# A change to a kernel

A Trainium2 kernel in raw Bass. Each change is traced through the code before it is run; then its result is given, and at the end why.

## The inputs

From the reference program:

~~~python
kernel_name = 'mk_decoder_postln_d4_seqx_r8_9e5bbc'
~~~

The reference program's inputs, by name, type and shape:

~~~text
x: float32 [4, 256, 256]
ctx_2048: float32 [4, 256, 256]
itok_BxS_13_99985: int32 [4, 256]
L0_attn_norm_scale: float32 [256]
L0_attn_split_scale: float32 [256]
L0_attn_Wq: float32 [256, 256]
L0_attn_Wk: float32 [128, 256]
L0_attn_Wv: float32 [128, 256]
L0_attn_Wo: float32 [256, 256]
L0_xattn_W_fc: float32 [256, 256]
L0_xattn_b_fc: float32 [256]
L0_xattn_W_q: float32 [256, 256]
L0_xattn_b_q: float32 [256]
L0_xattn_W_k: float32 [256, 256]
L0_xattn_b_k: float32 [256]
L0_xattn_W_v: float32 [256, 256, 1, 1]
L0_xattn_b_v: float32 [256]
L0_ffn_SU_ug: float32 [256]
L0_ffn_SU_dp: float32 [1024]
L0_ffn_Wscale_ug: float32 [2048]
L0_ffn_Wscale_dp: float32 [256]
L0_ffn_W_up: float32 [1024, 256]
L0_ffn_W_gate: float32 [1024, 256]
L0_ffn_W_down: float32 [256, 1024]
L1_attn_Wq: float32 [256, 256]
L1_attn_Wk: float32 [256, 256]
L1_attn_Wv: float32 [256, 256]
L1_attn_Wo: float32 [256, 256]
L1_xattn_Wh: float32 [2, 128, 128]
L1_xattn_wg_w: float32 [256, 256]
L1_xattn_wo_w: float32 [256, 256]
L1_xattn_gn_gamma: float32 [256]
L1_xattn_gn_beta: float32 [256]
L1_ffn_w1: float32 [1024, 256]
L1_ffn_b1: float32 [1024]
L1_ffn_w2: float32 [256, 1024]
L1_ffn_b2: float32 [256]
L2_attn_norm_w: float32 [256]
L2_attn_W_skip: float32 [256, 512]
L2_attn_W_in: float32 [256, 512]
L2_attn_conv_w: float32 [4, 1, 512]
L2_attn_conv_b: float32 [512]
L2_attn_W_delta_1: float32 [512, 128]
L2_attn_W_delta_2: float32 [128, 512]
L2_attn_b_delta_2: float32 [512]
L2_attn_W_B: float32 [512, 16]
L2_attn_W_C: float32 [512, 16]
L2_attn_A_log: float32 [512, 16]
L2_attn_W_D: float32 [512]
L2_attn_W_out: float32 [512, 256]
L2_xattn_Wq: float32 [256, 256]
L2_xattn_bq: float32 [256]
L2_xattn_Wkv: float32 [256, 512]
L2_xattn_bkv: float32 [512]
L2_xattn_Wp: float32 [256, 256]
L2_xattn_bp: float32 [256]
L2_ffn_gate_w: float32 [8, 256]
L2_ffn_w_up: float32 [704, 256]
L2_ffn_w_gate: float32 [704, 256]
L2_ffn_w_down: float32 [256, 704]
L2_ffn_up_A: float32 [8, 16, 256]
L2_ffn_up_B: float32 [8, 704, 16]
L2_ffn_gate_A: float32 [8, 16, 256]
L2_ffn_gate_B: float32 [8, 704, 16]
L2_ffn_down_A: float32 [8, 16, 704]
L2_ffn_down_B: float32 [8, 256, 16]
L3_attn_W_qkv: float32 [256, 768]
L3_attn_b_qkv: float32 [768]
L3_attn_W_out: float32 [256, 256]
L3_attn_b_out: float32 [256]
L3_ffn_gate_weight: float32 [64, 256]
L3_ffn_w_gate: float32 [64, 256, 96]
L3_ffn_w_up: float32 [64, 256, 96]
L3_ffn_w_down: float32 [64, 96, 256]
~~~

## The kernel

This version passes the check below. Parts that the changes do not touch are left out, as marked.

~~~python
from contextlib import ExitStack
import math
import numpy as np
import concourse.bass as bass
from concourse import mybir
from concourse.alu_op_type import AluOpType as ALU
ACT = mybir.ActivationFunctionType
F32 = mybir.dt.float32
BF16 = mybir.dt.bfloat16
I32 = mybir.dt.int32
AX = mybir.AxisListType
P = 128
B, S, D = 4, 256, 256
T = B * S
TILES = T // P
DC = D // P
HALF = 512
# ... lines 18 to 21 left out
STAGES = range(0, 12)
# ... lines 23 to 94 left out
        rows = lambda w: w.reshape(P, -1)
# ... lines 96 to 124 left out
class Core:
    def __init__(self, nc, ctx):
        self.nc, self.ctx = nc, ctx
# ... lines 128 to 130 left out
    def sem(self, name):
        if name not in self.sems:
            self.sems[name] = self.nc.alloc_semaphore(name)
            self.base[name] = 0
        return self.sems[name]
# ... lines 136 to 150 left out
    def sb(self, ctx, name, shape, dt=F32):
        return ctx.enter_context(self.nc.sbuf_tensor(name, shape, dt))
def attention_rings(k, ctx, label, turned=3):
# ... lines 154 to 177 left out
        def _(act):
            if before is not None:
                before[1](act)
            for g in filter(by_scalar, range(n)):
                act.wait_ge(filled, f0 + g + 1)
                evacuate(g, k.bank(g % 8), nc.scalar, True).then_inc(by_act, 1)
            if on_act is not None:
                on_act(act)
        @block.vector
        def _(dve):
            if before is not None:
                before[2](dve)
            if on_dve is not None:
                on_dve(dve)
            for g in (g for g in range(n) if not by_scalar(g)):
                dve.wait_ge(filled, f0 + g + 1)
                evacuate(g, k.bank(g % 8), nc.vector, False).then_inc(by_dve, 1)
        if on_sync is not None:
            @block.sync
            def _(sp):
                on_sync(sp)
        if on_pool is not None:
            @block.gpsimd
            def _(pool):
                on_pool(pool)
# ... lines 203 to 223 left out
def features_out(w, xT, chunks=DC):
# ... lines 225 to 230 left out
def rows_out(w, xT, width, chunks=DC):
# ... lines 232 to 244 left out
def layernorm_in(k, label, products, extras=(), times=1.0, out_scale=None, rows=None, eps=1e-5, turned_out=None,
                 follow=None):
    nc = k.nc
    residual, store = rows is None, k.store if rows is None else None
    rows = k.X if residual else rows
    XT, R, stats, mv, var, rstd = k.XT, k.R, k.stats, k.mv, k.var, k.rstd
# ... lines 251 to 262 left out
    with nc.Block(label) as block:
# ... lines 264 to 296 left out
        def _(dve):
            for i in range(TILES + 2):
                r = R[:, i % 4, :]
                if 1 <= i <= TILES:
                    dve.wait_ge(stats_done, s0 + i)
                    nc.vector.bn_aggr(mv[:, i - 1, :], stats[:, (i - 1) % 2, :]).then_inc(combined, 1)
# ... lines 303 to 318 left out
                if 1 <= i <= TILES:
                    dve.wait_ge(combined, c0 + i)
                    nc.vector.tensor_scalar(var[:, i - 1:i], mv[:, i - 1, 1:2], eps, None, ALU.add).then_inc(var_ready, 1)
                if i >= 2:
                    j = i - 2
                    dve.wait_ge(rstd_ready, r0 + j + 1)
                    nc.vector.tensor_scalar(rows[:, j, :], R[:, j % 4, :], mv[:, j, 0:1], rstd[:, j:j + 1],
                                            ALU.subtract, ALU.mult).then_inc(norm_done, 1)
                if i < TILES:
                    dve.wait_ge(sum_taken, m0 + i + 1)
                    if i >= 2:
                        dve.wait_ge(combined, c0 + i - 1)
                    nc.vector.bn_stats(stats[:, i % 2, :], r).then_inc(stats_done, 1)
        @block.gpsimd
        def _(pool):
# ... lines 334 to 345 left out
            for i in range(TILES):
                pool.wait_ge(var_ready, v0 + i + 1)
                nc.gpsimd.tensor_tensor(rstd[:, i:i + 1], var[:, i:i + 1], k.minus_half[:, :],
                                        ALU.pow).then_inc(rstd_ready, 1)
# ... lines 350 to 352 left out
        def _(act):
            def take_follow(j):
                act.wait_ge(follow_done, j + 1)
                follow_out(j, k.bank(4 + j % 4)).then_inc(follow_taken, 1)
            for i in range(TILES):
                act.wait_ge(rows_turned, t0 + i + 1)
                turned_out(i, k.bank(4 + i % 4)).then_inc(turned_taken, 1)
                if i >= 1 and follow is not None:
                    take_follow(i - 1)
            if follow is not None:
                take_follow(TILES - 1)
        if store is not None:
            @block.sync
            def _(sp):
                for i in range(TILES):
                    sp.wait_ge(norm_done, n0 + i + 1)
                    sp.dma_start(store[i], rows[:, i, :]).then_inc(k.sem("stored"), 16)
                sp.wait_ge(k.sem("stored"), 16 * TILES)
# ... lines 371 to 373 left out
def attention(k, label, units, per_row, scores, values, ends, n_act=3, n_of=4, row_banks=1,
# ... lines 375 to 379 left out
        k.sem(s) for s in names)
# ... lines 381 to 390 left out
    with nc.Block(label) as block:
# ... lines 392 to 439 left out
        def _(dve):
            def end_row(row):
# ... lines 442 to 445 left out
                ends(dve, row, row_bank(row)).then_inc(row_done, 1)
            for i in range(units + 3):
                if i < units:
# ... lines 449 to 451 left out
                    nc.vector.tensor_reduce(mx[:, i % 4, :],
                                            k.bank(i % 3).rearrange("p (h t) -> p h t", h=2)[:, :, :chunks(i) * P],
                                            AX.X, ALU.max, negate=True).then_inc(mx_ready, 1)
# ... lines 455 to 501 left out
def head_sums_divided(k, heads, hd, out, first=0, slot=None):
    nc, slot = k.nc, slot or hd + 1
    def ends(dve, row, bank):
# ... lines 505 to 518 left out
        def _(act):
            for i in range(TILES // 2):
                last = nc.scalar.activation(dst[:, i, :], src[:, i, :], ACT.Square, accum_out=k.ssq[:, i:i + 1])
            last.then_inc(k.sem("half_squared"), 1)
            act.wait_ge(k.sem("factors_ready"), k.at("factors_ready") + 1)
            for i in range(TILES // 2):
                nc.scalar.activation(dst[:, i, :], src[:, i, :], ACT.Copy, scale=k.inv[:, i:i + 1])
        @block.vector
        def _(dve):
            for i in range(TILES // 2, TILES):
                last = nc.vector.tensor_tensor_reduce(
                    out=dst[:, i, :], in0=src[:, i, :], in1=src[:, i, :], scale=1.0, scalar=0.0,
                    op0=ALU.mult, op1=ALU.add, accum_out=k.ssq[:, i:i + 1])
            k.link(dve, "dve_step", last)
            dve.wait_ge(k.sem("half_squared"), k.at("half_squared") + 1)
            finish(dve)
            nc.vector.engine_nop().then_inc(k.sem("factors_ready"), 1)
            for i in range(TILES // 2, TILES):
                nc.vector.tensor_scalar(dst[:, i, :], src[:, i, :], k.inv[:, i:i + 1], None, ALU.mult)
        @block.gpsimd
        def _(pool):
            pool.wait_ge(k.sem("power_base"), k.at("power_base") + 1)
            nc.gpsimd.tensor_tensor(k.powered[:, :], k.inv[:, :], k.powers[:, :], ALU.pow)\
                .then_inc(k.sem("power_done"), 1)
# ... lines 543 to 549 left out
def l0_attn(k, w):
    nc, heads, hd = k.nc, 4, 64
    wq, wk, wv, wo = (w(n, DC) for n in ("wq", "wk", "wv", "wo"))
    norm, split = w("norm"), w("split")
# ... lines 554 to 604 left out
        def _(dve):
            steps(dve)
# ... lines 607 to 614 left out
        def _(pe):
            for g in range(n):
                if g >= 4:
                    pe.wait_ge(gated_ready, d0 + g - 3)
                for out_, lhsT, rhs, start, stop in products(g, k.bank(2 * (g % 4)), k.bank(2 * (g % 4) + 1)):
                    last = nc.tensor.matmul(out_, lhsT, rhs, start=start, stop=stop, skip_group_check=True)
                last.then_inc(ready, 1)
        @block.scalar
        def _(act):
            for g in range(n):
                act.wait_ge(ready, g0 + g + 1)
                if g >= 4:
                    act.wait_ge(gated_ready, d0 + g - 3)
                nc.scalar.activation(k.gated[:, g % 4, :], k.bank(2 * (g % 4)), ACT.Silu,
                                     scale=gate_scale(g)).then_inc(silu_ready, 1)
        @block.vector
        def _(dve):
            if first is not None:
                first(dve)
            for g in range(n):
                dve.wait_ge(silu_ready, s0 + g + 1)
                nc.vector.scalar_tensor_tensor(out(g), k.bank(2 * (g % 4) + 1), up_scale(g), k.gated[:, g % 4, :],
                                               ALU.mult, ALU.mult).then_inc(gated_ready, 1)
                if mask is not None:
                    dve.wait_ge(gated_ready, d0 + g + 1)
                    nc.vector.tensor_tensor(out(g), out(g), mask(g), ALU.mult)
        if on_sync is not None:
            @block.sync
            def _(sp):
                on_sync(sp)
# ... lines 645 to 654 left out
def attention16(k, label, q, kk, v1, out, mask=None):
# ... lines 656 to 661 left out
        k.sem(s) for s in names)
# ... lines 663 to 668 left out
    ends = head_sums_divided(k, heads, hd, out, slot=32)
# ... lines 670 to 680 left out
    with nc.Block(f"{label}_attention") as block:
# ... lines 682 to 745 left out
        def _(dve):
            def end_row(row):
# ... lines 748 to 750 left out
                ends(dve, row, row_bank(row)).then_inc(row_done, 1)
# ... lines 752 to 831 left out
def l0_ffn(k, w):
    nc, inter = k.nc, 1024
    chunks = inter // P
    wug, wd, had = w("wug", DC), w("wd", chunks), w("had")
# ... lines 836 to 885 left out
def l1_attn(k, w):
    nc = k.nc
    wqk, wv, wo = w("wqk", DC), w("wv", DC), w("wo", DC)
    with ExitStack() as ctx:
# ... lines 890 to 916 left out
        def ends(dve, b, bank):
# ... lines 918 to 991 left out
        def _(act):
            for i in range(TILES):
                ins = nc.scalar.activation(k.squares[:, :width], src[:, i, :], ACT.Square, accum_out=k.ssq[:, i:i + 1])
                if i + 1 < TILES:
                    k.link(act, "act_step", ins)
            ins.then_inc(squared, 1)
            for i in filter(by_act, range(TILES)):
                act.wait_ge(added, d0 + i + 1)
                nc.scalar.activation(qrows[:, i, :], k.wide[:, i % 2, :width], ACT.Copy, bias=-ROUND).then_inc(taken, 1)
# ... lines 1001 to 1029 left out
        def _(pool):
            pool.wait_ge(k.sem("power_base"), k.at("power_base") + 1)
            nc.gpsimd.tensor_tensor(k.powered[:, :], k.inv[:, :], k.powers[:, :], ALU.pow)\
                .then_inc(k.sem("power_done"), 1)
# ... lines 1034 to 1039 left out
def l1_ffn(k, w):
    nc, inter = k.nc, 1024
    chunks = inter // P
    w1, w2, b1, b2 = w("w1", DC), w("w2", chunks), w("b1"), w("b2")
    with ExitStack() as ctx:
# ... lines 1045 to 1055 left out
            def _(act):
                nc.scalar.activation(sign1[:, :, :], w1, ACT.Sign)
                nc.scalar.activation(sign2[:, :, :], w2, ACT.Sign)
            @block.vector
            def _(dve):
                for n, wn in enumerate((w1, w2)):
                    nc.vector.tensor_reduce(sums[:, n:n + 1], wn, AX.XY, ALU.add, apply_absolute_value=True)
# ... lines 1063 to 1065 left out
        def turn(q, qT, n_chunks):
            def products(g, bank):
                half_bank = bank.bitcast(BF16)
                blocks = [(g * 8 + n) for n in range(8)]
# ... lines 1070 to 1126 left out
def l3_xattn(k, w):
    nc, experts, per_expert = k.nc, 4, 12500 // 4
    with ExitStack() as ctx:
        k.gated = k.sb(ctx, "l3x_gated", [P, 4, HALF])
        own, ids = k.sb(ctx, "l3x_own", [P, experts, T]), k.sb(ctx, "l3x_ids", [P, T], I32)
# ... lines 1132 to 1148 left out
        with nc.Block("l3x_up") as block:
# ... lines 1150 to 1162 left out
            def _(act):
                for g in range(units):
                    act.wait_ge(filled, g + 1)
                    if g >= 4:
                        act.wait_ge(gated_ready, g - 3)
                    nc.scalar.activation(k.gated[:, g % 4, :], k.bank(g % 8), ACT.Silu).then_inc(silu_ready, 1)
            @block.vector
            def _(dve):
                choose(dve)
                for g in range(units):
                    e, rest = divmod(g, 4)
                    m, cols = half_of(rest)
                    dve.wait_ge(silu_ready, g + 1)
                    nc.vector.tensor_tensor(h[:, e, m, cols], k.bank(g % 8), k.gated[:, g % 4, :],
                                            ALU.mult).then_inc(gated_ready, 1)
            @block.gpsimd
            def _(pool):
                pool.wait_ge(k.sem("l3x_chosen"), 1)
                for g in range(units):
                    e, rest = divmod(g, 4)
                    m, cols = half_of(rest)
                    pool.wait_ge(gated_ready, g + 1)
                    nc.gpsimd.tensor_tensor(h[:, e, m, cols], h[:, e, m, cols], own[:, e, cols],
                                            ALU.mult).then_inc(masked, 1)
            @block.sync
            def _(sp):
                sp.dma_start(ids[:, :], k.token_ids).then_inc(ids_loaded, 16)
# ... lines 1190 to 1200 left out
def l2_attn(k, w):
# ... lines 1202 to 1204 left out
    norm, conv_b, bd2, dskip, pick = (w(n) for n in ("norm", "conv_b", "bd2", "dskip", "pick"))
    with ExitStack() as ctx:
# ... lines 1207 to 1279 left out
            def _(act):
                nc.scalar.activation(a_neg[:, :, :], alog, ACT.Exp)
                k.link(act, act_step, nc.scalar.activation(tmp, tmp, ACT.Exp, scale=-1.0))
                for c in range(chunks):
                    nc.scalar.activation(tmp[:, c, :], tmp[:, c, :], ACT.Ln, bias=1.0).then_inc(log_ready, 1)
                nc.scalar.activation(a_neg[:, :, :], a_neg[:, :, :], ACT.Copy, scale=-1.0)
            @block.vector
            def _(dve):
                for c in range(chunks):
                    dve.wait_ge(log_ready, c + 1)
                    k.link(dve, "dve_step", nc.vector.scalar_tensor_tensor(delta[:, c, :], delta[:, c, :], 0.0,
                                                                           tmp[:, c, :], ALU.max, ALU.add))
                    nc.vector.tensor_tensor(dx[:, c, :], delta[:, c, :], x[:, c, :], ALU.mult)
        names = ("b_spread", "c_spread", "b_copied", "c_copied", "driven", "decay_ready", "scanned",
                 "weighed_by_dve", "weighed_by_pool", "summed", "gated")
        b_spread, c_spread, b_copied, c_copied, driven, decay_ready, scanned, by_dve, by_pool, summed, gated = (
# ... lines 1296 to 1303 left out
        with nc.Block("l2_scan") as block:
            @block.tensor
            def _(pe):
# ... lines 1307 to 1319 left out
                def sums(i, c):
# ... lines 1321 to 1327 left out
                    nc.tensor.matmul(sum_bank(c), k.identity[:, :], drive[:, (4 * i + c) % 8, :], start=n == 0,
                                     stop=n == states - 1, skip_group_check=True).then_inc(summed, 1)
# ... lines 1330 to 1344 left out
            def _(pool):
                def drives(i):
                    pool.wait_ge(b_copied, i + 1)
                    half = steps[i][0]
                    for c in range(chunks):
                        if i >= 2:
                            pool.wait_ge(summed, 4 * i - 7 + c)
# ... lines 1352 to 1362 left out
            def _(act):
# ... lines 1364 to 1373 left out
                def decays(i, c):
# ... lines 1375 to 1377 left out
                    source = delta[:, c, half * HALF:(half + 1) * HALF].rearrange("p (b t) -> p b t", b=2)
# ... lines 1379 to 1392 left out
            def _(dve):
# ... lines 1394 to 1410 left out
                def gate_half(half):
                    cols = slice(half * HALF, (half + 1) * HALF)
                    for c in range(chunks):
                        dve.wait_ge(summed, 4 * (half + 1) * states - chunks + c + 1)
# ... lines 1415 to 1433 left out
def l2_xattn(k, w):
# ... lines 1435 to 1438 left out
    with ExitStack() as ctx:
# ... lines 1440 to 1559 left out
            def _(pool):
                for g in range(16):
                    pool.wait_ge(copied_by_act, g + 1)
                    rows = (kk if g < 8 else q)[:, g % 8, :]
                    nc.gpsimd.tensor_tensor(rows, rows, bk if g < 8 else bq, ALU.add).then_inc(biased, 1)
                pool.wait_ge(v_scale, 1)
                nc.gpsimd.tensor_tensor(vT[:, :, :], vT[:, :, :], v_inv[:, :].unsqueeze(2).broadcast_to([P, DC, T]),
                                        ALU.mult).then_inc(v_scaled, 1)
# ... lines 1568 to 1616 left out
        with nc.Block("l2x_attention") as block:
# ... lines 1618 to 1653 left out
            def _(dve):
                for i in range(units + lag - 1):
# ... lines 1656 to 1675 left out
                    if i >= lag and (i - lag + 2) % heads == 0:
# ... lines 1677 to 1681 left out
                        nc.vector.tensor_tensor(
                            o[:, tile, :].rearrange("p (h d) -> p h d", h=heads),
                            k.bank(7)[:, :D].rearrange("p (h d) -> p h d", h=heads),
                            k.recip[:, :].unsqueeze(2).broadcast_to([P, heads, hd]), ALU.mult).then_inc(row_done, 1)
# ... lines 1686 to 1712 left out
            def _(sp):
                for u in range(1, units, 2):
                    sp.wait_ge(rounded, u + 1)
                    if u >= 6:
                        sp.wait_ge(added, u - 5)
                    sp.dma_start(pT_of(u), whole[:, u % 4, :], transpose=True).then_inc(turned_into[u // 2 % 3], 16)
# ... lines 1719 to 1722 left out
def l2_ffn(k, w):
    nc, experts, rank, hidden = k.nc, 8, 16, 704
# ... lines 1725 to 1727 left out
    wd, ua, ga, da = w("wd", chunks), w("ua", DC), w("ga", DC), w("da", chunks)
    ub, gb, db, iota = (w(n) for n in ("ub", "gb", "db", "iota"))
    U32 = mybir.dt.uint32
    with ExitStack() as ctx:
        logits, top = k.sb(ctx, "l2f_logits", [P, TILES, experts]), k.sb(ctx, "l2f_top", [P, TILES, 8])
        index, index_f = k.sb(ctx, "l2f_index", [P, TILES, 8], U32), k.sb(ctx, "l2f_index_f", [P, TILES, 8])
        chosen = k.sb(ctx, "l2f_chosen", [P, 2, 2, B])
        by_seq = k.sb(ctx, "l2f_by_seq", [8, S])
        mx, total = k.sb(ctx, "l2f_mx", [8, 1]), k.sb(ctx, "l2f_total", [8, 1])
        weight = k.sb(ctx, "l2f_weight", [P, 2, 2, B])
# ... lines 1738 to 1743 left out
        silu = k.sb(ctx, "l2f_silu", [P, 2, 2, HALF])
# ... lines 1745 to 1763 left out
        with nc.Block("l2f_experts") as block:
# ... lines 1765 to 1851 left out
            def _(dve):
# ... lines 1853 to 1858 left out
                nc.vector.tensor_copy(chosen[:, 0, :, :], tops[:, 0, 0:2, :])
                nc.vector.tensor_copy(chosen[:, 1, :, :], tops[:, 1, 0:2, :]).then_inc(chosen_ready, 1)
                k.link(dve, "dve_step", nc.vector.engine_nop())
                k.link(dve, "dve_step", nc.vector.tensor_copy(index_f[:, :, :], index[:, :, :]))
                for r in range(2):
                    last = nc.vector.tensor_tensor(pick[:, r, :, :].rearrange("p i (e n) -> p i e n", n=rank),
                                                   iota.unsqueeze(1).unsqueeze(3)
                                                   .broadcast_to([P, TILES, experts, rank]),
                                                   index_f[:, :, r].unsqueeze(2).unsqueeze(3)
                                                   .broadcast_to([P, TILES, experts, rank]),
# ... lines 1869 to 1871 left out
                nc.vector.tensor_reduce(mx[:, :], k.bank(6)[:8, :S], AX.X, ALU.max, negate=True).then_inc(seq_max, 1)
# ... lines 1873 to 1876 left out
                nc.vector.tensor_copy(weight[:, :, :, :].rearrange("p h r b -> p (h r b)"),
# ... lines 1878 to 1893 left out
                for i in range(units + 1):
# ... lines 1895 to 1901 left out
                    if i >= 1:
# ... lines 1903 to 1916 left out
                        nc.vector.tensor_tensor(product[:rows, 0, ring, :], k.bank(first_pair(u) + 1)[:rows, :],
                                                silu[:rows, 0, ring, :], ALU.mult).then_inc(first_gated, 1)
                        dve.wait_ge(second_silu, u + 1)
                        dve.wait_ge(gate_added, u + 1)
                        nc.vector.tensor_tensor(product[:rows, 1, ring, :], silu[:rows, 1, ring, :],
# ... lines 1922 to 1935 left out
            def _(pool):
                for u in range(units):
                    m, rows, ring = u % chunks, rows_of[u % chunks], u % 2
                    pool.wait_ge(first_weighed, u + 1)
                    pool.wait_ge(second_weighed, u + 1)
                    nc.gpsimd.tensor_tensor(mixed[:rows, m, half_cols(u)], ch[:rows, 0, ring, :],
                                            ch[:rows, 1, ring, :], ALU.add).then_inc(mixed_added, 1)
            @block.scalar
            def _(act):
# ... lines 1945 to 1961 left out
                for i in range(1, units + 1):
# ... lines 1963 to 1974 left out
                    nc.scalar.activation(silu[:rows, 0, ring, :], k.bank(first_pair(u))[:rows, :],
# ... lines 1976 to 1979 left out
                    nc.scalar.activation(silu[:rows, 1, ring, :], t_up[:rows, ring, :],
                                         ACT.Silu).then_inc(second_silu, 1)
        def out_products(i, bank):
            tile = slice(i * P, (i + 1) * P)
            return ([(bank[:, :D], mixed[:rows_of[m], m, tile], wd[:rows_of[m], m, :], m == 0, False, False)
                     for m in range(chunks)] + [(bank[:, :D], down[:, tile], db, False, True, False)])
        layernorm_in(k, "l2f_out", out_products)
    k.done_with("l2f_")
def l3_ffn(k, w):
    nc, experts, inter, chosen = k.nc, 64, 96, 8
    blocks = experts - 1 + T * chosen // P
# ... lines 1991 to 1998 stand in the diff
        kept = sb("kept", [P, TILES, experts], BF16)
        earlier_bf, ones_bf = sb("earlier_bf", [P, P], BF16), sb("ones_bf", [P, P], BF16)
        n_blocks, ends, base = sb("n_blocks", [P, experts]), sb("ends", [P, experts]), sb("base", [P, experts])
        place1 = sb("place1", [P, TILES, experts])
        places1, places = sb("places1", [P, TILES, chosen]), sb("places", [P, TILES, chosen])
        place_ids = sb("place_ids", [P, TILES, chosen], I32)
        block = sb("block", [P, TILES, chosen])
        block16, slot16 = sb("block16", [P, TILES, chosen], F16), sb("slot16", [P, TILES, chosen], F16)
# ... lines 2007 to 2023 stand in the diff
        (max_ready, exp_ready, kept_ready, ranked, expert_ready, expert_turned, digits_ready, slot_ready, by_block,
         scaled_ready, listed, ones_ready, numbers_ready, counted) = (k.sem("l3f_" + n) for n in names)
        lowest = -3.0e38
        spread = lambda t: t.unsqueeze(2).broadcast_to([P, TILES, experts])
        one_hot = lambda digit, i: (digit[:, i, :].unsqueeze(1).broadcast_to([P, P, chosen]), numbers16[:, :, :])
        with nc.Block("l3f_route") as block_:
            @block_.vector
            def _(dve):
# ... lines 2032 to 2042 left out
                step(nc.vector.tensor_scalar(n_blocks[:, :], k.bank(1)[:, :experts], 1.0 / P, 0.5 - 0.5 / P,
                                             ALU.mult, ALU.add))
                step(nc.vector.tensor_scalar(n_blocks[:, :], n_blocks[:, :], ROUND, -ROUND, ALU.add, ALU.add))
                step(nc.vector.tensor_tensor_scan(ends[:, :], k.ones[:, :experts], n_blocks[:, :], 0.0,
                                                  ALU.mult, ALU.add))
                step(nc.vector.tensor_tensor(base[:, :], ends[:, :], n_blocks[:, :], ALU.subtract))
                dve.wait_ge(ranked, 1)
                step(nc.vector.scalar_tensor_tensor(
                    place1[:, :, :], base[:, :].unsqueeze(1).broadcast_to([P, TILES, experts]), float(P),
# ... lines 2052 to 2066 left out
                for i in range(TILES):
                    nc.vector.tensor_tensor(in_block[:, i, :, :], *one_hot(block16, i), ALU.is_equal).then_inc(by_block, 1)
                    nc.vector.tensor_tensor(in_slot[:, i, :, :], *one_hot(slot16, i), ALU.is_equal).then_inc(slot_ready, 1)
                    if i == 0:
                        step(nc.vector.tensor_scalar(tmp[:, 0, :], ends[:, :], token[:, 0:1], None, ALU.is_le))
                        step(nc.vector.tensor_reduce(expert[:, :], tmp[:, 0, :], AX.X, ALU.add))
                        step(nc.vector.tensor_scalar(unused[:, :], expert[:, :], float(experts), None, ALU.is_equal))
                        nc.vector.scalar_tensor_tensor(expert[:, :], unused[:, :], past_end, expert[:, :],
                                                       ALU.mult, ALU.add).then_inc(expert_ready, 1)
                    if i == 1:
# ... lines 2077 to 2082 stand in the diff
                nc.vector.scalar_tensor_tensor(token_ids[:, :], k.bank(2)[:, :P], -1.0, unused_token[:, :],
                                               ALU.add, ALU.add)
            @block_.scalar
            def _(act):
                act.wait_ge(max_ready, 1)
                for i in range(TILES):
                    nc.scalar.activation(p[:, i, :], k.logits[:, i, :], ACT.Exp, bias=mx[:, i:i + 1]).then_inc(exp_ready, 1)
                act.wait_ge(numbers_ready, 1)
                for i in range(TILES):
                    act.wait_ge(by_block, i + 1)
                    nc.scalar.activation(in_block[:, i, :, :], in_block[:, i, :, :], ACT.Copy,
                                         scale=token1[:, i:i + 1]).then_inc(scaled_ready, 1)
            @block_.gpsimd
            def _(pool):
                nc.gpsimd.memset(ones_bf[:, :], 1.0)
                nc.gpsimd.tensor_copy(earlier_bf[:, :], earlier).then_inc(ones_ready, 1)
                nc.gpsimd.tensor_copy(numbers16[:, :, :], numbers.unsqueeze(2).broadcast_to([P, P, chosen]))
                nc.gpsimd.tensor_scalar(token1[:, :], token, 1.0, None, ALU.add).then_inc(numbers_ready, 1)
            @block_.sync
            def _(sp):
                sp.dma_start(k.moe_rows.rearrange("(i p) d -> p i d", p=P), k.X[:, :, :]).then_inc(rows_stored, 16)
            @block_.tensor
            def _(pe):
                pe.wait_ge(ones_ready, 1)
                pe.wait_ge(kept_ready, 1)
                for i in range(TILES):
                    last = nc.tensor.matmul(k.bank(1)[:, :experts], ones_bf[:, :], kept[:, i, :], start=i == 0,
# ... lines 2110 to 2113 left out
                for i in range(TILES - 1):
                    last = nc.tensor.matmul(by_tile[:, i + 1:, :], ones_bf[:, :], kept[:, i, :].unsqueeze(1)
                                     .broadcast_to([P, TILES - 1 - i, experts]), start=False, stop=i == TILES - 2,
                                     skip_group_check=True)
                last.then_inc(ranked, 1)
                for i in range(TILES):
                    pe.wait_ge(slot_ready, i + 1)
                    pe.wait_ge(scaled_ready, i + 1)
                    for n in range(chosen):
                        last = nc.tensor.matmul(k.bank(2)[:, :P], in_slot[:, i, :, n], in_block[:, i, :, n],
                                                start=i == 0 and n == 0, stop=i == TILES - 1 and n == chosen - 1,
                                                skip_group_check=True)
                    if i == 0:
                        pe.wait_ge(expert_ready, 1)
# ... lines 2128 to 2154 stand in the diff
                        sp.wait_ge(down_done, b - w_ring + 1)
                    sp.dma_start(of_expert[:, b % w_ring, :], k.experts[e]).then_inc(loaded[b % w_ring], 16)
                    if b >= w_ring:
# ... lines 2158 to 2172 stand in the diff
                    pe.wait_ge(x_copied, b + 1)
                    if b >= 2:
                        pe.wait_ge(h_done, b - 1)
                    for n in range(2):
                        for c in range(DC):
                            last = nc.tensor.matmul(k.bank(2 + b % 2)[:inter, n * P:(n + 1) * P],
                                                    wgu[:, b % w_ring, c, n * inter:(n + 1) * inter], xT[:, b % 3, c, :],
                                                    start=c == 0, stop=c == DC - 1, skip_group_check=True)
                    last.then_inc(gates_done, 1)
                def down(b):
                    pe.wait_ge(h_done, b + 1)
                    if b >= 2:
                        pe.wait_ge(y_copied, b - 1)
                    nc.tensor.matmul(k.bank(4 + b % 2)[:, :D], h[:inter, b % 2, :], wd[:inter, b % w_ring, :],
                                     start=True, stop=True, skip_group_check=True).then_inc(down_done, 1)
# ... lines 2188 to 2190 left out
                for b in range(blocks):
                    if b + 2 < blocks:
                        turn(b + 2)
                    if b + 1 < blocks:
                        gates(b + 1)
                    down(b)
            @block_.scalar
            def _(act):
                for b in range(blocks + 1):
                    if b < blocks:
                        act.wait_ge(gates_done, b + 1)
                        if b >= 2:
                            act.wait_ge(h_done, b - 1)
                        nc.scalar.activation(silu[:inter, b % 2, :], k.bank(2 + b % 2)[:inter, :P],
                                             ACT.Silu).then_inc(silu_done, 1)
                    if b:
                        n = b - 1
                        act.wait_ge(down_done, n + 1)
                        if n >= y_ring:
                            act.wait_ge(y_stored[n % y_ring], 16 * (n // y_ring))
                        nc.scalar.activation(y_out[:, n % y_ring, :], k.bank(4 + n % 2)[:, :D],
                                             ACT.Copy).then_inc(y_copied, 1)
            @block_.vector
            def _(dve):
                step = lambda ins: k.link(dve, "dve_step", ins)
                def copy_x(b):
                    dve.wait_ge(x_turned, b + 1)
                    if b >= 3:
                        dve.wait_ge(gates_done, b - 2)
                    nc.vector.tensor_copy(xT[:, b % 3, :, :].rearrange("p c t -> p (c t)"),
                                          k.bank(b % 2)[:, :D]).then_inc(x_copied, 1)
                def normalise():
                    dve.wait_ge(exp_ready, TILES)
                    step(nc.vector.tensor_tensor(p[:, :, :], p[:, :, :], kept[:, :, :], ALU.mult))
                    step(nc.vector.tensor_reduce(total[:, :], p[:, :, :], AX.X, ALU.add))
                    step(nc.vector.reciprocal(total[:, :], total[:, :]))
                    step(nc.vector.tensor_tensor(p[:, :, :], p[:, :, :], spread(total[:, :]), ALU.mult))
                def weights_by_place(i):
                    step(nc.vector.tensor_tensor(tmp[:, :, :], place1[:, i, :].unsqueeze(1)
                                                 .broadcast_to([P, chosen, experts]),
                                                 places1[:, i, :].unsqueeze(2).broadcast_to([P, chosen, experts]),
                                                 ALU.is_equal))
                    step(nc.vector.tensor_tensor(tmp[:, :, :], tmp[:, :, :], p[:, i, :].unsqueeze(1)
                                                 .broadcast_to([P, chosen, experts]), ALU.mult))
                    step(nc.vector.tensor_reduce(weight[:, i, :], tmp[:, :, :], AX.X, ALU.add))
                copy_x(0)
                copy_x(1)
                for b in range(blocks):
                    if b + 2 < blocks:
                        copy_x(b + 2)
                    dve.wait_ge(silu_done, b + 1)
                    if b >= 2:
                        dve.wait_ge(down_done, b - 1)
                    nc.vector.tensor_tensor(h[:inter, b % 2, :], silu[:inter, b % 2, :],
                                            k.bank(2 + b % 2)[:inter, P:2 * P], ALU.mult).then_inc(h_done, 1)
                    if b == 8:
# ... lines 2247 to 2283 stand in the diff
                    nc.vector.bn_stats(k.stats[:, i % 2, :], y[:, i, :]).then_inc(stats_done, 1)
                    dve.wait_ge(stats_done, i + 1)
                    nc.vector.bn_aggr(k.mv[:, i, :], k.stats[:, i % 2, :]).then_inc(combined, 1)
                    dve.wait_ge(combined, i + 1)
                    nc.vector.tensor_scalar(k.var[:, i:i + 1], k.mv[:, i, 1:2], 1e-5, None, ALU.add).then_inc(var_ready, 1)
                def norm(i):
                    dve.wait_ge(rstd_ready, i + 1)
                    nc.vector.tensor_scalar(k.X[:, i, :], y[:, i, :], k.mv[:, i, 0:1], k.rstd[:, i:i + 1],
                                            ALU.subtract, ALU.mult).then_inc(normed, 1)
                for i in range(TILES):
                    for n in range(chosen):
# ... lines 2295 to 2312 stand in the diff
    with ExitStack() as ctx:
        k = Core(nc, ctx)
        k.experts = experts
        k.moe_rows = nc.dram_tensor("moe_rows", (T, D), F32, kind="Internal").ap()
        k.moe_out = nc.dram_tensor("moe_out", ((63 + T * 8 // P) * P, D), F32, kind="Internal").ap()
        sb = lambda name, shape, dt=F32: k.sb(ctx, name, shape, dt)
        k.psum = ctx.enter_context(nc.psum_tensor("psum", [P, 8, HALF], F32))
        k.bank = lambda i: k.psum[:, i, :]
        k.X, k.XT, k.ctxT = sb("X", [P, TILES, D]), sb("XT", [P, DC, T]), sb("ctxT", [P, DC, T])
        k.consts = sb("consts", [P, consts.shape[1]])
        k.identity, k.half_heads = k.consts[:, :P], k.consts[:, P:]
        k.R, k.stats = sb("R", [P, 4, D]), sb("stats", [P, 2, 6])
        k.mv, k.var, k.rstd = sb("mv", [P, TILES, 2]), sb("var", [P, TILES]), sb("rstd", [P, TILES])
        k.minus_half = sb("minus_half", [P, 1])
        k.logits = sb("logits", [P, TILES, 64])
        k.ssq, k.inv, k.powers, k.powered = (sb(n, [P, TILES]) for n in ("ssq", "inv", "powers", "powered"))
        k.mx, k.recip = sb("mx", [P, 4, 2]), sb("recip", [P, 16])
        k.token_ids = tokens
        k.identity_bf, k.ones = sb("identity_bf", [P, P], BF16), sb("ones", [P, P])
        widest = [max([packs[s].shape[1] for s in STAGES[n::2] if s in packs] + [1]) for n in range(2)]
        arena = [sb("arena0", [P, widest[0]]), sb("arena1", [P, widest[1]])]
        loaded = [k.sem("arena0_loaded"), k.sem("arena1_loaded")]
        loads = [0, 0]
        def load(eng, n):
            stage = STAGES[n]
            if stage not in packs:
# ... lines 2339 to 2343 left out
        with nc.Block("start") as block:
            @block.sync
            def _(sp):
                sp.dma_start(k.X[:, :, :], x).then_inc(first, 16)
                sp.dma_start(k.consts[:, :], consts).then_inc(first, 16)
                load(sp, 0)
                sp.dma_start(k.ctxT[:, :, :], ctxT).then_inc(later, 16)
                sp.wait_ge(first, 32)
            @block.vector
            def _(dve):
                nc.vector.memset(k.minus_half[:, :], -0.5)
                nc.vector.memset(k.ones[:, :], 1.0)
                dve.wait_ge(first, 32)
                nc.vector.tensor_copy(k.identity_bf[:, :], k.identity[:, :])
        for n, stage in enumerate(STAGES):
            with nc.Block(f"weights{stage}") as block:
                @block.sync
                def _(sp):
                    if n + 1 < len(STAGES):
                        load(sp, n + 1)
                    if stage in packs:
                        sp.wait_ge(loaded[n % 2], 16 * loads[n % 2])
                    if n == 1:
                        sp.wait_ge(later, 16)
            def w(name, chunks=None, stage=stage, n=n):
                at, width = layouts[stage][name]
                piece = arena[n % 2][:, at:at + width]
                return piece if chunks is None else piece.rearrange("p (c m) -> p c m", c=chunks)
            if n + 1 < len(STAGES):
                k.next_loaded = (loaded[(n + 1) % 2], 16 * loads[(n + 1) % 2])
                k.w_next = lambda name, chunks, w=w, n=n: w(name, chunks, STAGES[n + 1], n + 1)
            k.store = out.rearrange("b (i p) d -> (b i) p d", p=P) if n + 1 == len(STAGES) else None
            SUBLAYERS[stage](k, w)
def kernel(**inputs):
    import concourse.bacc as _bacc
    from concourse.bass_utils import run_bass_kernel_spmd as _run
    nc = _bacc.Bacc("TRN2", target_bir_lowering=False, num_devices=1)
    a = {name: np.asarray(v) for name, v in inputs.items()}
    rows = lambda v: v.reshape(T, D).reshape(TILES, P, D).transpose(1, 0, 2)
    cols = lambda v: v.reshape(T, D).T.reshape(DC, P, T).transpose(1, 0, 2)
    arrays = {"in_x": rows(a["x"]), "in_ctxT": cols(a["ctx_2048"]),
              "in_consts": np.concatenate([np.eye(P, dtype=np.float32), head_constants()], 1),
              "in_tokens": np.broadcast_to(a["itok_BxS_13_99985"].reshape(1, T), (P, T))}
    gu = np.stack([a["L3_ffn_w_gate"], a["L3_ffn_w_up"]]).reshape(2, 64, DC, P, 96)
    down = np.zeros((64, P, D), np.float32)
# ... lines 2389 to 2391 left out
    for stage in STAGES:
# ... lines 2393 to 2399 left out
    decoder(nc, layouts, ins["in_x"], ins["in_ctxT"], ins["in_consts"],
            ins["in_tokens"], {stage: ins[f"in_pack{stage}"] for stage in STAGES if layouts[stage]},
# ... lines 2402 to 2404 left out
~~~

## The check

Each version is built for the chip and then run in the instruction-level simulator with its race detector on. The run must end, and the outputs must be finite and agree with the reference within bounds. A version can fail by a data race, a semaphore race, a deadlock, NaN or inf, wrong values, a read of memory that it has not written, or a refusal by the build. The simulator fills memory that was never written with NaN and refuses most reads of bytes that still belong to an earlier tile.

## Change 1, to the kernel above

~~~diff
--- before.py
+++ after.py
@@ -1991,8 +1991,10 @@
     numbers, token_past, earlier = w("numbers"), w("token"), w("earlier")
     token, past_end = token_past[:, :TILES], token_past[:, TILES:]
     F16 = mybir.dt.float16
-    x_ring, w_ring, y_ring = 8, 6, 8
+    gathers = blocks + TILES * chosen
+    rows_kept, in_flight, w_ring, y_ring, settled = 64, 8, 6, 8, 5
     with ExitStack() as ctx:
+        route = ctx.enter_context(ExitStack())
         sb = lambda name, shape, dt=F32: k.sb(ctx, "l3f_" + name, shape, dt)
         p, top, tmp = sb("p", [P, TILES, experts]), sb("top", [P, TILES, 8]), sb("tmp", [P, chosen, experts])
         mx, total = sb("mx", [P, TILES]), sb("total", [P, TILES])
@@ -2007,17 +2009,12 @@
         numbers16, token1 = sb("numbers16", [P, P, chosen], F16), sb("token1", [P, TILES])
         unused_token = sb("unused_token", [P, P])
         unused = sb("unused", [P, 1])
-        in_block = sb("in_block", [P, TILES, P, chosen], F16)
-        in_slot = sb("in_slot", [P, TILES, P, chosen], F16)
         expert, experts_row = sb("expert", [P, 1]), sb("experts_row", [1, P], I32)
         token_ids = sb("token_ids", [P, P], I32)
         weight = sb("weight", [P, TILES, chosen])
-        rows, xT = sb("rows", [P, x_ring, D]), sb("xT", [P, 3, DC, P])
-        of_expert = sb("of_expert", [P, w_ring, DC * 2 * inter + D])
-        wgu = of_expert[:, :, :DC * 2 * inter].rearrange("p n (c f) -> p n c f", c=DC)
-        wd = of_expert[:, :, DC * 2 * inter:]
-        silu, h = sb("silu", [P, 2, P]), sb("h", [P, 2, P])
-        y_out, y = sb("y_out", [P, y_ring, D]), sb("y", [P, TILES, D])
+        used = sb("used", [1, 1], I32)
+        in_block = k.sb(route, "l3f_in_block", [P, TILES, P, chosen], F16)
+        in_slot = k.sb(route, "l3f_in_slot", [P, TILES, P, chosen], F16)
         rows_stored = k.sem("l3f_rows_stored")
         names = ("max", "exp", "kept", "ranked", "expert", "expert_turned", "block_ready", "slot_ready", "by_block",
                  "scaled", "listed", "ones_ready", "numbers_ready", "counted")
@@ -2077,6 +2074,7 @@
                         dve.wait_ge(expert_turned, 1)
                         nc.vector.tensor_copy(experts_row[:, :], k.bank(3)[:1, :P])
                         nc.vector.tensor_copy(place_ids[:, :, :], places[:, :, :])
+                        nc.vector.tensor_copy(used[:, :], ends[0:1, experts - 1:experts])
                 dve.wait_ge(listed, 1)
                 step(nc.vector.tensor_scalar(unused_token[:, :], k.bank(2)[:, :P], 0.0, token1[:, 0:1],
                                              ALU.is_equal, ALU.mult))
@@ -2128,27 +2126,58 @@
                         nc.tensor.matmul(k.bank(3)[:1, :P], expert[:, :], k.identity[:, :], start=True, stop=True,
                                          is_transpose=True, skip_group_check=True).then_inc(expert_turned, 1)
                 last.then_inc(listed, 1)
-        names = ("x_turned", "x_copied", "gates_done", "silu_done", "h_done", "down_done", "y_copied", "weighed")
-        x_turned, x_copied, gates_done, silu_done, h_done, down_done, y_copied, weighed = (
+        route.close()
+        rows, xT = sb("rows", [P, rows_kept, D]), sb("xT", [P, 3, DC, P])
+        of_expert = sb("of_expert", [P, w_ring, DC * 2 * inter + D])
+        wgu = of_expert[:, :, :DC * 2 * inter].rearrange("p n (c f) -> p n c f", c=DC)
+        wd = of_expert[:, :, DC * 2 * inter:]
+        silu, h = sb("silu", [P, 2, P]), sb("h", [P, 2, P])
+        y_out, y = sb("y_out", [P, y_ring, D]), sb("y", [P, TILES, D])
+        names = ("x_turned", "x_copied", "gates_done", "silu_done", "h_done", "down_done", "y_copied", "weighed",
+                 "blocks_stored")
+        x_turned, x_copied, gates_done, silu_done, h_done, down_done, y_copied, weighed, blocks_stored = (
             k.sem("l3f_" + n) for n in names)
-        gathered = [k.sem(f"l3f_gathered{n}") for n in range(x_ring)]
+        names = ("summed", "stats", "combined", "variance", "rstd", "normed")
+        summed, stats_done, combined, var_ready, rstd_ready, normed = (k.sem("l3f_out_" + n) for n in names)
+        gathered = [k.sem(f"l3f_gathered{n}") for n in range(in_flight)]
         loaded = [k.sem(f"l3f_loaded{n}") for n in range(w_ring)]
         y_stored = [k.sem(f"l3f_y_stored{n}") for n in range(y_ring)]
         with nc.Block("l3f_experts") as block_:
             @block_.gpsimd
             def _(pool):
+                def gather(g, source, ids):
+                    if g >= in_flight:
+                        pool.wait_ge(gathered[g % in_flight], 16 * (g // in_flight))
+                    if g >= rows_kept:
+                        pool.wait_ge(x_turned, g - rows_kept + 1)
+                    nc.gpsimd.indirect_dma_start(rows[:, g % rows_kept, :], None, source,
+                                                 bass.IndirectOffsetOnAxis(ids, 0)).then_inc(gathered[g % in_flight], 16)
+                def rstd(i):
+                    pool.wait_ge(var_ready, i + 1)
+                    nc.gpsimd.tensor_tensor(k.rstd[:, i:i + 1], k.var[:, i:i + 1], k.minus_half[:, :],
+                                            ALU.pow).then_inc(rstd_ready, 1)
                 pool.wait_ge(rows_stored, 16)
                 for b in range(blocks):
-                    if b >= x_ring:
-                        pool.wait_ge(x_turned, b - x_ring + 1)
-                    nc.gpsimd.indirect_dma_start(
-                        rows[:, b % x_ring, :], None, k.moe_rows,
-                        bass.IndirectOffsetOnAxis(token_ids[:, b:b + 1], 0)).then_inc(gathered[b % x_ring], 16)
+                    gather(b, k.moe_rows, token_ids[:, b:b + 1])
+                last_used = pool.value_load(used[0:1, 0:1], min_val=T * chosen // P, max_val=blocks)
+                pool.wait_ge(blocks_stored, last_used)
+                nc.gpsimd.tensor_copy(k.rstd[:, 0:1], k.var[:, 0:1])
+                for j in range(TILES * chosen):
+                    gather(blocks + j, k.moe_out, place_ids[:, j // chosen, j % chosen:j % chosen + 1])
+                    if j >= 40 and j % 4 == 0:
+                        rstd((j - 40) // 4)
+                rstd(TILES - 2)
+                rstd(TILES - 1)
             @block_.sync
             def _(sp):
+                def stored(b):
+                    sp.wait_ge(y_stored[b % y_ring], 16 * (b // y_ring + 1))
+                    sp.sem_inc(blocks_stored, 1)
                 def store(b):
                     sp.wait_ge(y_copied, b + 1)
                     sp.dma_start(k.moe_out[b * P:(b + 1) * P, :], y_out[:, b % y_ring, :]).then_inc(y_stored[b % y_ring], 16)
+                    if b >= settled:
+                        stored(b - settled)
                 for b in range(blocks):
                     e = sp.value_load(experts_row[0:1, b:b + 1], min_val=0, max_val=experts - 1)
                     if b >= w_ring:
@@ -2158,15 +2187,21 @@
                         store(b - w_ring)
                 for b in range(blocks - w_ring, blocks):
                     store(b)
+                for b in range(blocks - settled, blocks):
+                    stored(b)
+                for i in range(TILES):
+                    sp.wait_ge(normed, i + 1)
+                    sp.dma_start(k.store[i], k.X[:, i, :]).then_inc(k.sem("stored"), 16)
+                sp.wait_ge(k.sem("stored"), 16 * TILES)
             @block_.tensor
             def _(pe):
                 def turn(b):
-                    pe.wait_ge(gathered[b % x_ring], 16 * (b // x_ring + 1))
+                    pe.wait_ge(gathered[b % in_flight], 16 * (b // in_flight + 1))
                     if b >= 2:
                         pe.wait_ge(x_copied, b - 1)
                     for c in range(DC):
                         last = nc.tensor.transpose(k.bank(b % 2)[:, c * P:(c + 1) * P],
-                                                   rows[:, b % x_ring, c * P:(c + 1) * P], k.identity[:, :])
+                                                   rows[:, b % rows_kept, c * P:(c + 1) * P], k.identity[:, :])
                     last.then_inc(x_turned, 1)
                 def gates(b):
                     pe.wait_ge(loaded[b % w_ring], 16 * (b // w_ring + 1))
@@ -2247,37 +2282,13 @@
                         normalise()
                     elif b >= 20 and b % 10 == 0 and b // 10 - 2 < TILES:
                         weights_by_place(b // 10 - 2)
-        names = ("summed", "stats", "combined", "variance", "rstd", "normed")
-        summed, stats_done, combined, var_ready, rstd_ready, normed = (k.sem("l3f_out_" + n) for n in names)
-        with nc.Block("l3f_combine") as block_:
-            @block_.gpsimd
-            def _(pool):
-                def rstd(i):
-                    pool.wait_ge(var_ready, i + 1)
-                    nc.gpsimd.tensor_tensor(k.rstd[:, i:i + 1], k.var[:, i:i + 1], k.minus_half[:, :],
-                                            ALU.pow).then_inc(rstd_ready, 1)
-                for n in range(y_ring):
-                    pool.wait_ge(y_stored[n], 16 * len(range(n, blocks, y_ring)))
-                for j in range(TILES * chosen):
-                    if j >= x_ring:
-                        pool.wait_ge(weighed, j - x_ring + 1)
-                    nc.gpsimd.indirect_dma_start(
-                        rows[:, j % x_ring, :], None, k.moe_out,
-                        bass.IndirectOffsetOnAxis(place_ids[:, j // chosen, j % chosen:j % chosen + 1], 0)
-                    ).then_inc(gathered[j % x_ring], 16)
-                    if j % chosen == chosen - 1 and j >= 2 * chosen:
-                        rstd(j // chosen - 2)
-                rstd(TILES - 2)
-                rstd(TILES - 1)
-            @block_.vector
-            def _(dve):
                 def add_row(j):
                     i, n = divmod(j, chosen)
-                    earlier_gathers = len(range(j % x_ring, blocks, x_ring))
-                    dve.wait_ge(gathered[j % x_ring], 16 * (earlier_gathers + j // x_ring + 1))
+                    g = blocks + j
+                    dve.wait_ge(gathered[g % in_flight], 16 * (g // in_flight + 1))
                     if n:
                         dve.wait_ge(weighed, j)
-                    nc.vector.scalar_tensor_tensor(y[:, i, :], rows[:, j % x_ring, :], weight[:, i, n:n + 1],
+                    nc.vector.scalar_tensor_tensor(y[:, i, :], rows[:, g % rows_kept, :], weight[:, i, n:n + 1],
                                                    (y if n else k.X)[:, i, :], ALU.mult, ALU.add).then_inc(weighed, 1)
                 def spread_of(i):
                     dve.wait_ge(weighed, chosen * (i + 1))
@@ -2295,18 +2306,11 @@
                         add_row(chosen * i + n)
                         if n == 1 and i:
                             spread_of(i - 1)
-                        if n == 2 and i >= 3:
-                            norm(i - 3)
-                norm(TILES - 3)
+                        if n in (4, 6) and i >= 6:
+                            norm(2 * i - 12 + (n - 4) // 2)
                 spread_of(TILES - 1)
-                norm(TILES - 2)
-                norm(TILES - 1)
-            @block_.sync
-            def _(sp):
-                for i in range(TILES):
-                    sp.wait_ge(normed, i + 1)
-                    sp.dma_start(k.store[i], k.X[:, i, :]).then_inc(k.sem("stored"), 16)
-                sp.wait_ge(k.sem("stored"), 16 * TILES)
+                for i in range(TILES - 4, TILES):
+                    norm(i)
 SUBLAYERS = {0: l0_attn, 1: l0_xattn, 2: l0_ffn, 3: l1_attn, 4: l1_xattn, 5: l1_ffn, 6: l2_attn, 7: l2_xattn,
              8: l2_ffn, 9: l3_attn, 10: l3_xattn, 11: l3_ffn}
 def decoder(nc, layouts, x, ctxT, consts, tokens, packs, experts, out):
~~~

### Trace

1. The hunks, in order.
   - Constants: `x_ring` (8) goes. `rows_kept` = 64, `in_flight` = 8 and `settled` = 5 arrive, with a nested stack `route`.
   - Allocation: `used` [1,1] I32 is new. `in_block` and `in_slot` move to `route`; rows, xT, of_expert, silu, h, y_out and y move after it.
   - Route block, DVE: `used` is copied from `ends`.
   - Experts block: Pool gets one gather ring for both phases, a `value_load`, a register-valued wait, a small copy and the rstd calls. SP gets `stored`, `sem_inc` and the final stores. PE uses new indices.
   - Combine block: removed, its DVE part appended to the experts DVE program with a new norm schedule.

2. Space. `in_block` and `in_slot` are 8*128*8*2 = 16384 bytes each, 32 KiB together. After `route.close()`: rows 64*256*4 = 64 KiB, xT 3 KiB, of_expert 6*640*4 = 15 KiB, silu and h 2 KiB, y_out and y 16 KiB, so 100 KiB. Before, 32+8+3+15+2+16 = 76 KiB were live together. Growth is 24 KiB. The arena widths are in left-out lines, so the total cannot be formed. The visible persistent buffers are modest (X, XT, ctxT 24 KiB, R 4, logits 2), and the visible weights suggest some tens of KiB of arenas. Nothing printed shows the usable 208 KiB exceeded.

3. Stack order. Do live buffers sit above the freed ones? `in_block` and `in_slot` are the last two tensors allocated before the close; only semaphores follow. Closing an ExitStack twice is harmless. The freed bytes become `rows`, written by Pool's gathers in the next Block. The old readers were PE matmuls and ACT scales. The same boundary already orders `token_ids` (DVE last write, next-block Pool read, no semaphore), so the Block end is what separates them, and the DVE's `listed` wait covers the last matmuls besides.

4. `used`. `ends` is an inclusive scan of block counts, equal on all partitions, written through `step`. The copy reads partition 0, column 63, and converts float to int on DVE; start partitions are both 0. The value is the sum of ceil(n_e/128), at least 64 and at most 127, which fits `min_val=64, max_val=127`. Pool reads it in the next Block.

5. Gather ring. blocks = 63+64 = 127, gathers run g = 0..190.
   - g=0: no waits, sem 0, slot 0. g=8: waits gathered[0] >= 16, which gather 0 alone gives. g=64: waits gathered[0] >= 128 and x_turned >= 1; slot 0 was read by `turn(0)`.
   - g=127 (j=0): gathered[7] >= 240, from g = 7..119, 15 gathers; x_turned >= 64, slot 63, last turned as block 63.
   - g=190: x_turned >= 127, slot 62, the value of block 126. The 64 output rows take 64 distinct slots, so no `weighed` wait is needed.
   - Consumers wait 16*(g//8+1). For g=127 that is 256, and g=135 is issued only after 256 is seen. At most one DMA is in flight per semaphore, so the partial-count hazard of shared DMA semaphores in the Trainium skill's "DMA: Bandwidth & Descriptors" does not arise.

6. y stores. `store(b)` for b >= 5 is followed by `stored(b-5)`, which waits y_stored[(b-5)%8] >= 16*((b-5)//8+1). For b=13: stored(8) waits slot 0 >= 32; store(16) on slot 0 comes later. The tail does stored(122..126), for 127 increments in all. `sem_inc` is a sequencer operation, but it follows a wait for the full DMA count, so block b is in DRAM when it fires.

7. Does the register wait free the right reads? Places lie below `ends[63]` blocks, so gathers read rows of blocks 0..last_used-1. Blocks last_used..126 may be stored while gathers run. Those bytes are disjoint from the rows actually addressed. A detector that took the indirect source as the whole of moe_out would object; the bytes themselves do not overlap.

8. Deadlock. The Pool wait needs SP to reach last_used stores. SP needs y_copied and down_done, those need PE, ACT and DVE, and they need gathers 0..126, already issued. DVE reaches `add_row(0)` only after its last h. SP's in-loop `stored` waits only on issued DMAs. No cycle.

9. rstd against gathers. rstd(i) sits after gather j=40+4i for i=0..5. Its variance is produced after `add_row(8(i+1)+1)`: i=0 needs j=9, i=5 needs j=57, and gather 60 has been issued. rstd(6) needs j=57+... corrected next.

10. Correction: the index is 8i+9, so i=5 needs j=49 and i=6 needs j=57; i=7 needs j=63. All are issued. norm(0) sits at i=6, n=4, after add_row(52); it needs rstd(0) at Pool's j=40. norm(1) follows add_row(54). norm(2), norm(3) fall in tile 7, norm(4..7) at the end: eight norms, in order, and `normed` matches SP's order.

11. DVE data. `weight` is finished at b=90 through `step`. y chains through `weighed` >= j; `spread_of(i)` waits 8(i+1). add_row for tile i reads k.X at n=0, before norm(i) overwrites it. The moe_rows store's reading of k.X ended before gathers, which DVE has waited on.

12. The added Pool copy `k.rstd[:, 0:1]` from `k.var[:, 0:1]`. Both hold data from earlier sublayers, so nothing unwritten is read. The real rstd(0) rewrites column 0 on Pool, on the same partitions per core, before rstd_ready. Is the read of var[0] ordered before DVE's write in spread_of(0)? DVE writes after gather j=9 landed, issued by Pool after the copy. The copy carries no increment, and the Trainium skill's "GPSIMD Engine Reference" warns that cores do not wait for each other between Pool instructions, so the chain is program order on Pool plus ten DMAs. Each core executes its own instructions in order; a slow core for a one-column copy against ten completed gathers is only formally unordered. A detector that demands the copy's completion would flag it; one that treats the Pool queue as in order would not. The printed lines do not settle which.

13. PE and PSUM. `turn` reads rows[b % 64] after its own gathered count; banks are unchanged, and the combine uses none.

14. Weighing. Ring counts, waits, norm order and reuse close. The riskiest accesses are the early moe_out gathers, closed by `pool.wait_ge(blocks_stored, last_used)`, and the copy's read of var[0], held by Pool order ahead of `gather`. A data race is the first failure to expect if either is judged strictly; passing appears more likely.

Verdict before the run: it passes the check (chance of passing: 63 in 100).

### Result

The version failed with a data race.

~~~text
RaceCondition: Single-core race (core 0)
WRITE(var) without proper synchronization with prior op READ(var) which is Pool instruction #509, but this WRITE is only synchronized with Pool instructions through #381.
Prior Instruction I-17002 :  PL TensorCopy wait:S[l3f_blocks_stored]>=R[Pool_tmp_load_l3f_used_16992] out=[dt.float32@rstd_set:[[8, 128], [1, 1]]] in=[dt.float32@var_set:[[8, 128], [1, 1]]] 
Current Instruction I-23142 : DVE TensorScalarPtr wait:S[l3f_out_combined]>=1 out=[dt.float32@var_set:[[8, 128], [1, 1]]] in=[dt.float32@mv_set+1:[[16, 128], [1, 1]], 0.00001] op0=AluOpType.add reverse0=False op1=AluOpType.bypass reverse1=False apply_transpose=False is_tensor_scalar_addr=False is_scalar_tensor_tensor=False is_tensor_tensor_scan=False negate_second_output=False  update:S[l3f_out_variance]++1
  F
~~~

## Trying a fix

Step 12 found it: Pool #509 is the copy reading `var`, and the DVE add with `update:S[l3f_out_variance]++1` knows Pool only through #381. A repair needs operands nobody later writes; `k.minus_half` into idle `k.powered` also spares `rstd(0)` an unsignalled rewrite of `k.rstd`.

~~~diff
--- before.py
+++ after.py
@@ -2162,5 +2162,5 @@
                 last_used = pool.value_load(used[0:1, 0:1], min_val=T * chosen // P, max_val=blocks)
                 pool.wait_ge(blocks_stored, last_used)
-                nc.gpsimd.tensor_copy(k.rstd[:, 0:1], k.var[:, 0:1])
+                nc.gpsimd.tensor_copy(k.powered[:, 0:1], k.minus_half[:, :])
                 for j in range(TILES * chosen):
                     gather(blocks + j, k.moe_out, place_ids[:, j // chosen, j % chosen:j % chosen + 1])
~~~

The copy still carries the wait on `blocks_stored`, but reads a constant written only in the start block and writes a column that no printed line of `l3_ffn` touches. Neither `var` nor `rstd` then has an unsignalled Pool access. No count or space changes. What remains is a fault hidden behind the first one, most plausibly late stores to `moe_out` beside the gathers; the run had already reached `spread_of(0)`, so a pass is likely. Chance of passing: 85 in 100.

The patched version passed the check.

The run confirms that the race is gone; nothing was run on a chip. The patch cures it by taking the copy off `var`, and gives up no overlap. The forecast's claim that `powered` is untouched covers printed lines alone, so "idle" rests partly on left-out ones; so does "written only in the start block". "an unsignalled rewrite" is wrong: `rstd(0)` carries `.then_inc(rstd_ready, 1)`; the copy's write lacked an increment. That second pair was not tested alone. "A repair needs operands nobody later writes" is too strict: an increment on the copy, awaited by DVE before it writes `var`, would order the pair as well (not run).

## Why change 1 failed

By the check's rule, a write needs order after the earlier read's own completion; as the Trainium skill's "GPSIMD Engine Reference" puts it, completion gates what waits on that instruction's semaphore. Before the change, Pool read `var` here only in `rstd`, whose increment `norm` awaited.

On a chip the result would not suffer (not run). The copied value is dead: `rstd(0)` rewrites the same column from the same start partition, each core after its own copy, before `rstd_ready` lets DVE read it.

The trace in hindsight. Step 12 went wrong in its judgement. It found the exact pair, wrote that "The copy carries no increment", then called the access "only formally unordered" and said "The printed lines do not settle which". It let a later gather's landing stand in for the copy's completion.

The printed code decides it: the copy is the one Pool compute instruction in this block without `.then_inc`, and `gathered` is incremented by `indirect_dma_start` alone. The page that the step itself cited goes against that inference: an instruction's completion does not hold back the next Pool instruction.

The step also did not say that the copied value is never used, though it noted the rewrite; that separates the checker's objection from harm.

Step 9's need of j=57 for i=5 was false, and step 10 rightly made it 49. Step 14 repeated the error of step 12 when it called the copy's read of var[0] "held by Pool order ahead of `gather`"; it also named the `moe_out` gathers beside the copy. The patched version keeps their register wait and still lets later stores overlap in time, and it passes, so step 7's conditional worry was not borne out.

To carry over. When a Pool compute instruction is added without an increment, list its reads as well as its writes and find a wait that covers its completion before another engine overwrites what it read or touches what it wrote. The landing of a DMA that Pool issued later, with no wait for that instruction or drain on Pool in between, is not such a wait.
